# A change to a kernel

A Trainium2 kernel in raw Bass. Each change is traced through the code before it is run; then its result is given, and at the end why.

## The inputs

From the reference program:

~~~python
kernel_name = 'mk_gnn_ffn_d2_gnn_r8_2711c7'
~~~

The reference program's inputs, by name, type and shape:

~~~text
x: float32 [12500, 256]
src: int32 [212500]
dst: int32 [212500]
L0_gnn_W: float32 [256, 256]
L0_gnn_att_src: float32 [4, 64]
L0_gnn_att_dst: float32 [4, 64]
L0_gnn_bias: float32 [256]
L0_ffn_Wr: float32 [256, 8]
L0_ffn_br: float32 [8]
L0_ffn_W1: float32 [8, 256, 256]
L0_ffn_b1: float32 [8, 256]
L0_ffn_g1: float32 [8, 256]
L0_ffn_be1: float32 [8, 256]
L0_ffn_m1: float32 [8, 256]
L0_ffn_v1: float32 [8, 256]
L0_ffn_W2: float32 [8, 256, 256]
L0_ffn_b2: float32 [8, 256]
L0_ffn_g2: float32 [8, 256]
L0_ffn_be2: float32 [8, 256]
L0_ffn_m2: float32 [8, 256]
L0_ffn_v2: float32 [8, 256]
L0_ffn_Wo: float32 [8, 256, 256]
L0_ffn_bo: float32 [8, 256]
L1_gnn_W: float32 [256, 256]
L1_gnn_att_src: float32 [8, 32]
L1_gnn_att_dst: float32 [8, 32]
L1_gnn_bias: float32 [256]
L1_gnn_gamma: float32 [256]
L1_gnn_beta: float32 [256]
L1_ffn_W_gat: float32 [256, 16]
L1_ffn_att_src: float32 [4, 4]
L1_ffn_att_dst: float32 [4, 4]
L1_ffn_b_gat: float32 [16]
L1_ffn_ln_gamma: float32 [16]
L1_ffn_ln_beta: float32 [16]
L1_ffn_W1: float32 [4, 256, 512]
L1_ffn_b1: float32 [4, 512]
L1_ffn_W2: float32 [4, 512, 256]
L1_ffn_b2: float32 [4, 256]
L1_ffn_edge_index: int32 [2, 131072]
~~~

## The kernel

This version passes the check below. Parts that the changes do not touch are left out, as marked.

~~~python
from contextlib import ExitStack
import concourse.bass as bass
from concourse import mybir
ALU = mybir.AluOpType
ACT = mybir.ActivationFunctionType
AX = mybir.AxisListType
F32 = mybir.dt.float32
I32 = mybir.dt.int32
P = 128
NODES, DIM = 12500, 256
NB = -(-NODES // P)
CHUNK = 4
# ... lines 13 to 30 left out
class Ctx:
# ... lines 32 to 46 left out
    def sem(self, name):
        self.sems.append(self.nc.alloc_semaphore(f"{self.stage}_{name}"))
        return self.sems[-1]
def loop(eng, start, stop):
    return eng.bass.Fori(start, stop, engines=(eng.engine,), hint_back_edge=True)
class Link:
    def __init__(self, eng, sem, base=0):
        self.eng, self.sem, self.base, self.n = eng, sem, base, 0
# ... lines 55 to 57 left out
    def __call__(self, ins):
        self.n += 1
        ins.then_inc(self.sem, 1)
        self.eng.wait_ge(self.sem, self.base + self.n)
def make_constants(nc, c):
# ... lines 63 to 67 left out
    filled, shaped = c.sem("filled"), c.sem("shaped")
# ... lines 69 to 85 left out
def sort_keys(nc, K, name, src, dst, keys, tag, own, tables):
# ... lines 87 to 99 left out
    with Ctx(nc, name) as c:
# ... lines 101 to 106 left out
        loaded, numbered, made, stepped, turned, moved = (
            c.sem(n) for n in ("loaded", "numbered", "made", "stepped", "turned", "moved"))
# ... lines 109 to 116 left out
        with nc.Block() as block:
# ... lines 118 to 131 left out
            def _(dve):
# ... lines 133 to 180 left out
                for j in range(1, PB + 1):
                    if j < PB:
                        tables.count(dve, j, 0)
                    for q in range(Q):
                        dve.wait_ge(turned, (j - 1) * 2 * Q + q + 1)
                        (keep, turn), (o_keep, o_turn) = flips(j, across[q][:, :, :]), flips(
                            j, columns(keys[1 - now], q))
                        nc.vector.tensor_copy(o_keep, keep).then_inc(moved, 1)
                        ts(o_turn, turn, -1.0, None, ALU.mult).then_inc(moved, 1)
# ... lines 190 to 227 left out
class FirstTables:
# ... lines 229 to 232 left out
        self.N = table.shape[0] // P // 2
# ... lines 234 to 236 left out
    def place(self, c):
# ... lines 238 to 247 left out
        self.x_in = [c.sem(f"x_in{s}") for s in range(2 * L)]
        self.stored = [c.sem(f"stored{s}") for s in range(self.STORES)]
        (self.counted, self.var_ready, self.sd_ready, self.inverted, self.scaled, self.xn_ready, self.xT_ready,
         self.xT_copied, self.h_ready, self.h_copied) = (c.sem(n) for n in (
# ... lines 252 to 335 left out
    def multiply(self, pe, slot):
        nc, pairs = self.nc, self.pairs[slot]
        def turn(n):
# ... lines 339 to 355 left out
        for n in pairs[0:2]:
            turn(n)
        for n in pairs:
            rows(n)
            if n + 2 in pairs:
                turn(n + 2)
class RouterOrder:
    SLOTS, LOCAL, SEP, PIECES = 6, 4, 32, 7
    def __init__(self, nc, K, c, name, src, dst, sorted_keys, seps, firsts, start, count):
# ... lines 365 to 386 left out
        (self.loaded, self.numbered, self.made, self.stepped, self.turn_ready, self.turned, self.moved, self.emptied,
         self.settled, self.kept, self.firsts_in, self.row_ready, self.seps_in, self.word_ready, self.words_in,
         self.ended, self.start_in) = (c.sem(name + n) for n in (
# ... lines 390 to 427 left out
    def turn(self, pe, banks, count):
# ... lines 429 to 434 left out
    def vector(self, dve, banks):
# ... lines 436 to 492 left out
        for j in range(1, self.PB + 1):
            now = j % 2
            for q, bank in enumerate(banks):
                dve.wait_ge(turned, turns + q + 1)
                (keep, turn), (o_keep, o_turn) = flips(j, bank[:, :, :]), flips(j, columns(keys[now], q))
                nc.vector.tensor_copy(o_keep, keep).then_inc(moved, 1)
                ts(o_turn, turn, -1.0, None, ALU.mult).then_inc(moved, 1)
# ... lines 500 to 577 left out
class EdgeSums:
    G, LAG = 42, 1
    def __init__(self, nc, K, c, cols, H, F, table, sorted_keys, start, count, nodes, made, fill, rsum, endi, has):
# ... lines 581 to 600 left out
        self.rows_in = [c.sem(f"rerows_in{j}") for j in range(2)]
        (self.loaded, self.numbered, self.moved, self.ready, self.began_in, self.ad_in, self.piece, self.diff_ready,
         self.exp_ready, self.piece_done, self.kept) = (c.sem("re" + n) for n in (
# ... lines 604 to 621 left out
        dst, dstf, inner, before = self.dst, self.dstf, self.lone, self.run
# ... lines 623 to 685 left out
    def highs(self, dve, g, col, n, landed):
# ... lines 687 to 700 left out
        dve.wait_ge(*landed)
# ... lines 702 to 731 left out
    def finish(self):
        nc, K, H, W, D, X, NG = self.nc, self.K, self.H, self.W, self.D, self.X, self.NG
        col, n = self.span(NG)
        with Ctx(nc, "rf") as c:
# ... lines 736 to 741 left out
            met, join = c.sb("met", [P, X]), c.sb("join", [P, 3, W])
            merged = c.sb("merged", [P, X])
            (ch, spread, rows_turned, step_ready, step_exp, state_ready, back, met_in, join_ready, join_exp, merge_ready,
             merge_out) = (c.sem(q) for q in (
# ... lines 746 to 820 left out
def edge_layout(nc, K, name, keys, cols, lay, lasts, arena):
    KB = cols // P
    assert keys.shape[1] == cols and KB % 4 == 0
    with Ctx(nc, name) as c:
# ... lines 825 to 833 left out
        before = c.sb("before", [P, 1])
# ... lines 835 to 840 left out
        (numbered, shifted, beside_in, src_ready, src_done, low_ready, low_done, mark_ready, reach_ready, kept, reach_in,
         head_ready, tallied, tally_ready, counted, cont_ready, scaled, turned, taken, stored, ch) = (c.sem(n) for n in (
# ... lines 843 to 849 left out
        here, there, after = nodef[:, 1:cols + 1], nodef[:, 0:cols], nodef[:, 2:cols + 2]
        with nc.Block() as block:
# ... lines 852 to 884 left out
            def _(pe):
                def turn(g):
# ... lines 887 to 897 left out
                for g in range(len(groups) // 2):
                    turn(g)
                pe.wait_ge(mark_ready, 1)
                for g in range(len(groups) // 2, len(groups)):
                    turn(g)
                pe.wait_ge(head_ready, 1)
                for k in range(KB):
                    mm = nc.tensor.matmul(tallyp[:, 0, 0:NB], tiled(srcf)[:, k, :], tiled(pads)[:, k, 0:NB],
                                          start=(k == 0), stop=(k == KB - 1))
                mm.then_inc(tallied, 1)
                pe.wait_ge(tally_ready, 1)
                nc.tensor.matmul(countp[:, 0, 0:NB], upto[:, :], tally[:, :], start=True, stop=True)
                nc.tensor.matmul(countp[:, 1, 0:NB], K["ones"][:, :], tally[:, :], start=True, stop=True)\
                    .then_inc(counted, 1)
            @block.vector
            def _(dve):
                link = Link(dve, ch)
                tt, ts, stt = nc.vector.tensor_tensor, nc.vector.tensor_scalar, nc.vector.scalar_tensor_tensor
                copy = nc.vector.tensor_copy
                ints = keys[:, :].bitcast(I32)
                def take(g):
                    f, k = groups[g]
                    dve.wait_ge(turned, g + 1)
                    copy(views[f][:, k:k + 4, :], turnp[g % 4][:, :, :]).then_inc(taken, 1)
                link(ts(work, ints, NODE_MASK, None, ALU.bitwise_and))
                dve.sem_inc(src_ready, 1)
                link(nc.vector.memset(beside[:, :], 0.0))
                link(copy(beside[:, 1:P + 1], K["ident"][:, :]))
                link(nc.vector.memset(none[:, :], -1.0))
                link(ts(node[:, :], ints, NODE_BITS + 1, NODE_MASK, ALU.arith_shift_right, ALU.bitwise_and))
                link(copy(here, node[:, :]))
                dve.sem_inc(shifted, 1)
                link(ts(last[:, :], tiled(here)[:, :, P - 1], float(NB * P - 1), None, ALU.min))
                dve.sem_inc(reach_ready, 1)
                dve.wait_ge(src_done, 1)
                link(ts(work, node[:, :], P - 1, None, ALU.bitwise_and))
                dve.sem_inc(low_ready, 1)
                link(ts(pads, here, float(NB * P), -4.0 * P, ALU.is_ge, ALU.mult))
                dve.wait_ge(low_done, 1)
                link(stt(out=low, in0=low, scalar=-1.0, in1=pads, op0=ALU.mult, op1=ALU.add))
                dve.sem_inc(mark_ready, 1)
                dve.wait_ge(beside_in, 1)
                link(copy(nodef[:, 0:1], besidep[:, 0, 0:1]))
                link(copy(nodef[:, cols + 1:cols + 2], besidep[:, 0, 1:2]))
                link(nc.vector.memset(nodef[0:1, 0:1], -1.0))
                link(tt(ends[:, :, 0, :], tiled(here), tiled(there), ALU.not_equal))
                link(tt(ends[:, :, 1, :], tiled(here), tiled(after), ALU.not_equal))
                link(nc.vector.tensor_reduce(cont[:, :, :], ends[:, :, :, :], AX.X, ALU.max))
                link(ts(cont[:, :, :], cont[:, :, :], LOW, None, ALU.mult))
                dve.sem_inc(cont_ready, 1)
                for g in range(len(groups) // 2):
                    take(g)
                link(ts(headi[:, 0, :], tiled(node[:, :])[:, :, 0], P - 1, None, ALU.bitwise_and))
                link(ts(headi[:, 1, :], tiled(node[:, :])[:, :, 0], 7, None, ALU.arith_shift_right))
                link(copy(headf[:, :, :], headi[:, :, :]))
                dve.wait_ge(turned, len(groups) // 2)
                for q, t in enumerate((srcf, pads)):
                    link(tt(tiled(t), K["iota"][:, :].unsqueeze(1).to_broadcast([P, KB, P]),
                            headf[:, q, :].unsqueeze(2).to_broadcast([P, KB, P]), ALU.is_equal))
                dve.sem_inc(head_ready, 1)
                dve.wait_ge(numbered, 2)
                link(copy(before[:, :], minus[:, :]))
                link(ts(upto[:, :], K["iota"][:, :], before[:, 0:1], None, ALU.is_gt))
                for g in range(len(groups) // 2, len(groups)):
                    take(g)
                dve.wait_ge(tallied, 1)
                link(copy(tally[:, :], tallyp[:, 0, 0:NB]))
                dve.sem_inc(tally_ready, 1)
                dve.wait_ge(reach_in, 16)
                link(ts(away, reach[:, 0:cols], -1.0, before[:, 0:1], ALU.mult, ALU.add))
                link(ts(away, away, P - 1, None, ALU.bitwise_and))
                link(tt(step, reach[:, 1:cols + 1], reach[:, 0:cols], ALU.subtract))
                link(tt(side[:, :, 1], away, step, ALU.is_ge))
                dve.sem_inc(mark_ready, 1)
                dve.wait_ge(counted, 1)
                link(nc.vector.tensor_tensor_scan(tile[:, :], K["ones"][:, 0:NB], countp[:, 1, 0:NB], -1.0, ALU.mult,
                                                  ALU.add))
                link(tt(tile[:, :], tile[:, :], countp[:, 1, 0:NB], ALU.subtract))
                link(tt(tile[:, :], tile[:, :], countp[:, 0, 0:NB], ALU.add))
                link(copy(tilei[:, :], tile[:, :]))
                link(ts(rank[:, :], tilei[:, :], LOT - 1, None, ALU.bitwise_and))
                link(ts(tilei[:, :], tilei[:, :], 2, 9, ALU.arith_shift_right, ALU.logical_shift_left))
                link(tt(rank[:, :], rank[:, :], tilei[:, :], ALU.bitwise_or))
                assert LOT == 4 and P == 128
                link(tt(lasts, rank[:, :], quadi[:, 0:1].to_broadcast([P, NB]), ALU.bitwise_or))
def sum_messages(nc, K, name, tiles, H, table, lay, sums, room, beside):
# ... lines 984 to 990 stand in the diff
    assert tiles % T == 0 and N % 2 == 1 and H % 4 == 0 and T % BANKS == 0 and LOTS % RING == 0 and LOTS % HELD == 0
    with Ctx(nc, name) as c:
        slot = [room[:, a * T * R:(a + 1) * T * R].rearrange("p (t r) -> p t r", r=R) for a in range(2)]
        now = room[:, 2 * T * R:2 * T * R + HELD * LOT * W].rearrange("p (s w) -> p s w", w=W)
        carried = c.sb("carried", [P, W])
        src = [c.sb(f"src{a}", [P, T], I32) for a in range(2)]
        side = [c.sb(f"side{a}", [P, T, 2]) for a in range(2)]
        mark, keep = ([side[a][:, :, q] for a in range(2)] for q in range(2))
        ends = [c.sb(f"ends{a}", [P, 2, P]) for a in range(2)]
        fm, lm = ([ends[a][:, q, :] for a in range(2)] for q in range(2))
        both_cont = [c.sb(f"cont{a}", [P, T, 2]) for a in range(2)]
        cont = [both_cont[a][:, :, :].rearrange("p t q -> p q t") for a in range(2)]
        to = [c.sb(f"to{q}", [P, LOT, P]) for q in range(RING)]
        inn, innt = c.sb("inn", [P, P]), c.sb("innt", [P, T])
        fill, fwd, ad, bwd = (c.sb(n, [P, G, P]) for n in ("fill", "fwd", "ad", "bwd"))
        score, low = c.sb("score", [P, 2, G, P]), c.sb("low", [P, G, P])
        tails, cin = c.sb("tails", [P, 2, G, T]), c.sb("cin", [P, 2, G, T])
        over = c.sb("over", [P, 2, G, T + 1])
        heads, cinb = c.sb("heads", [P, G, T]), c.sb("cinb", [P, G, T])
        passb = c.sb("passb", [P, G, T + 1])
        fixc = c.sb("fixc", [P, G])
        asrc = c.sb("asrc", [P, 2 * H, T])
        fix = c.sb("fix", [1, H])
        sump = [c.ps(f"sump{j}", [P, 512]) for j in range(BANKS)]
        inp, backp, firstp, fixp = (c.ps(n, [P, 512]) for n in ("inp", "backp", "firstp", "fixp"))
        src_in, meta_in, landed = ([c.sem(f"{n}{a}") for a in range(2)] for n in ("src_in", "meta_in", "landed"))
        (a_turned, d_turned, f_turned, weighed, exp_ready, fix_exp, fix_ready, fixed, corrected, msg_ready, cleared,
         scanned, picked, absolute, to_ready, summed, added, passed) = (c.sem(n) for n in (
             "a_turned", "d_turned", "f_turned", "weighed", "exp_ready", "fix_exp", "fix_ready", "fixed", "corrected",
             "msg_ready", "cleared", "scanned", "picked", "absolute", "to_ready", "summed", "added", "passed"))
        held = [c.sem(f"held{s}") for s in range(HELD)]
        METAS = 1 + P // T + 1
        with nc.Block() as block:
            @block.sync
            def _(sp):
                def load_src(a, k):
                    sp.dma_start(src[a][:, :], lay["srcs"][:, bass.ds(k * T, T)]).then_inc(src_in[a], 16)
                def load_meta(a, k):
                    sp.dma_start(side[a][:, :, :], lay["side"][:, bass.ds(k * T, T), :]).then_inc(meta_in[a], 16)
                    for q in range(P // T):
                        sp.dma_start(ends[a][q * T:(q + 1) * T, :, :].rearrange("t q e -> t (q e)"),
                                     lay["ends"][bass.ds(k * (2 * T * P), 2 * T * P)].rearrange("(t e) -> t e", e=2 * P))\
                          .then_inc(meta_in[a], 16)
                    sp.dma_start(both_cont[a][:, :, :].rearrange("p t q -> p (t q)"),
                                 lay["cont"][bass.ds(k * (2 * T), 2 * T)].partition_broadcast(P))\
                      .then_inc(meta_in[a], 16)
                def again(i, r):
                    a, k = r, i * 2 + r + 2
                    sp.wait_ge(landed[a], i * (16 * T) + 16 * T)
                    load_src(a, k)
                    keep_lots(k - 2)
                    load_meta(a, k)
                def keep_lots(k):
                    for q in range(LOTS):
                        sp.wait_ge(added, k * T + (q + 1) * LOT + BANKS)
                        s = q % HELD
                        sp.dma_start(sums[bass.ds((k * LOTS + q) * P, P), :],
                                     now[:, s * LOT:(s + 1) * LOT, :].rearrange("p u w -> p (u w)"))\
                          .then_inc(held[s], 16)
                for a in range(2):
                    load_src(a, a)
                    load_meta(a, a)
                if beside is not None:
                    beside(sp)
                with loop(sp, 0, N // 2 - 1) as i:
                    for r in range(2):
                        again(i, r)
                again(N // 2 - 1, 0)
                for k in (N - 2, N - 1):
                    keep_lots(k)
                for s in range(HELD):
                    sp.wait_ge(held[s], N * LOTS // HELD * 16)
            @block.gpsimd
            def _(pool):
                def gather(a, u):
                    nc.gpsimd.indirect_dma_start(
                        slot[a][:, u, :], None, table,
                        bass.IndirectOffsetOnAxis(ap=src[a][:, u:u + 1], axis=0)).then_inc(landed[a], 16)
                def again(i, r):
                    pool.wait_ge(src_in[r], i * 16 + 32)
                    for q in range(LOTS):
                        pool.wait_ge(summed, i * (2 * T) + r * T + (q + 1) * LOT + RING * LOT)
                        pool.sem_inc(passed, 1)
                        for u in range(LOT):
                            gather(r, q * LOT + u)
                for a in range(2):
                    pool.wait_ge(src_in[a], 16)
                    pool.sem_inc(passed, 1)
                    for u in range(T):
                        gather(a, u)
                with loop(pool, 0, N // 2 - 1) as i:
                    for r in range(2):
                        again(i, r)
                again(N // 2 - 1, 0)
            @block.scalar
            def _(act):
                def rows_to(a, k, q, turn):
                    act.wait_ge(meta_in[a], turn * (16 * METAS) + 16 * METAS)
                    act.wait_ge(summed, k * T + (q + 1) * LOT)
                    s = q % RING
                    for u in range(LOT):
                        ab = nc.scalar.activation(to[s][:, u, :], K["iota"][:, :], ACT.Abs,
                                                  bias=mark[a][:, q * LOT + u:q * LOT + u + 1])
                    ab.then_inc(absolute, 1)
                    act.wait_ge(absolute, k * LOTS + q + 1)
                    nc.scalar.activation(to[s][:, :, :], to[s][:, :, :], ACT.Relu, bias=K["ones"][:, 0:1], scale=-1.0)\
                      .then_inc(to_ready, 1)
                def weights(a, k):
                    act.wait_ge(d_turned, k + 1)
                    nc.scalar.activation(slot[a][:, :, WC], backp[:, 0:G * P].rearrange("p (h t) -> p t h", t=T),
                                         ACT.Exp).then_inc(exp_ready, 1)
                    act.wait_ge(f_turned, k + 1)
                    nc.scalar.activation(fix[0:1, :], firstp[0:1, 0:G * P].rearrange("p (h t) -> p h t", t=T)[:, :, 0],
                                         ACT.Exp).then_inc(fix_exp, 1)
                def pick(a, k, turn):
                    act.wait_ge(landed[a], turn * (16 * T) + 16 * T)
                    act.wait_ge(weighed, k * STEPS)
                    nc.scalar.copy(asrc[:, :, :], slot[a][:, :, AC].rearrange("p t h -> p h t")).then_inc(picked, 1)
                def early(a, k, turn):
                    rows_to(a, k, 0, turn)
                    weights(a, k)
                    for q in range(1, LOTS // 2 + 1):
                        rows_to(a, k, q, turn)
                def late(a, k, turn):
                    for q in range(LOTS // 2 + 1, LOTS):
                        rows_to(a, k, q, turn)
                act.sem_inc(summed, RING * LOT)
                pick(0, 0, 0)
                early(0, 0, 0)
                with loop(act, 0, N // 2 - 1) as i:
                    pick(1, i * 2 + 1, i)
                    late(0, i * 2, i)
                    early(1, i * 2 + 1, i)
                    pick(0, i * 2 + 2, i + 1)
                    late(1, i * 2 + 1, i)
                    early(0, i * 2 + 2, i + 1)
                pick(1, N - 2, N // 2 - 1)
                late(0, N - 3, N // 2 - 1)
                early(1, N - 2, N // 2 - 1)
                late(1, N - 2, N // 2 - 1)
                pick(0, N - 1, N // 2)
                early(0, N - 1, N // 2)
                late(0, N - 1, N // 2)
            @block.tensor
            def _(pe):
                def turn_in(k):
                    pe.wait_ge(picked, k + 1)
                    for g in range(2 * G):
                        mm = nc.tensor.transpose(inp[:, g * P:(g + 1) * P],
                                                 asrc[:, 4 * g:4 * g + 4, :].rearrange("p h t -> p (h t)"),
                                                 K["ident"][:, :])
                    mm.then_inc(a_turned, 1)
                def turn_back(k):
                    pe.wait_ge(weighed, k * STEPS + 17)
                    for g in range(G):
                        mm = nc.tensor.transpose(backp[:, g * P:(g + 1) * P], low[:, g, :], K["ident"][:, :])
                    mm.then_inc(d_turned, 1)
                    pe.wait_ge(weighed, k * STEPS + 19)
                    for g in range(G):
                        mm = nc.tensor.transpose(firstp[0:1, g * P:(g + 1) * P], fixc[:, g:g + 1], K["ident"][:, :])
                    mm.then_inc(f_turned, 1)
                def correct(k):
                    pe.wait_ge(to_ready, k * LOTS + 1)
# ... lines 1154 to 1156 left out
                def add_up(a, k, u):
                    if u % LOT == 0:
                        pe.wait_ge(to_ready, k * LOTS + u // LOT + 1)
                    pe.wait_ge(msg_ready, k * T + u + 1)
                    pe.wait_ge(added, k * T + u + 1)
                    nc.tensor.matmul(sump[u % BANKS][:, 0:W], to[u // LOT % RING][:, u % LOT, :], slot[a][:, u, 0:W],
                                     start=True, stop=True).then_inc(summed, 1)
                def early(a, k):
                    for u in range(HEAD):
# ... lines 1166 to 1168 left out
                def both(b, a, k):
                    turn_in(k)
                    for u in range(HEAD, T):
                        if u == HEAD + 15:
                            turn_back(k)
                        add_up(b, k - 1, u)
                    early(a, k)
# ... lines 1176 to 1178 left out
                with loop(pe, 0, N // 2 - 1) as i:
                    both(0, 1, i * 2 + 1)
                    both(1, 0, i * 2 + 2)
                both(0, 1, N - 2)
                for u in range(HEAD, T):
# ... lines 1184 to 1187 left out
                for u in range(HEAD, T):
                    add_up(0, N - 1, u)
            @block.vector
            def _(dve):
# ... lines 1192 to 1195 left out
                def weigh(s, a, k, turn):
                    done = lambda n: dve.wait_ge(weighed, k * STEPS + n)
                    halved = lambda n: dve.wait_ge(scanned, k * 5 + n)
                    if s == 0:
                        dve.wait_ge(meta_in[a], turn * (16 * METAS) + 16 * METAS)
# ... lines 1201 to 1237 left out
                    elif s == 5:
# ... lines 1239 to 1241 left out
                        m.then_inc(scanned, 1)
# ... lines 1243 to 1245 left out
                    elif s == 6:
                        halved(1)
                        for g in range(G):
                            m = scan(back(bwd[:, g, :]), back(lm[a]), back(fwd[:, g, :]), LOW, ALU.add, ALU.max)
                        m.then_inc(scanned, 1)
                        done(10)
                        tt(score[:, 0, :, :], inp[:, 0:G * P].rearrange("p (g e) -> p g e", e=P), ad[:, :, :], ALU.add)\
                            .then_inc(weighed, 1)
                    elif s == 7:
                        halved(2)
                        for g in range(G):
                            m = turn32(heads[:, g, :], bwd[:, g, 0:T])
                        m.then_inc(scanned, 1)
                    elif s == 8:
                        halved(3)
                        for g in range(G):
                            m = scan(back(passb[:, g, 0:T]), back(cont[a][:, 1, :]), back(heads[:, g, :]), LOW, ALU.add,
                                     ALU.max)
                        m.then_inc(scanned, 1)
                    elif s == 9:
                        halved(4)
                        for g in range(G):
                            m = turn32(cinb[:, g, :], passb[:, g, 1:T + 1])
                        m.then_inc(scanned, 1)
                    elif s == 10:
                        halved(5)
                        for g in range(G):
                            m = scan(back(bwd[:, g, :]), back(lm[a]), back(fwd[:, g, :]), cinb[:, g, 0:1],
                                     ALU.add, ALU.max)
                        m.then_inc(weighed, 1)
                    elif s == 11:
                        done(12)
                        tt(score[:, 1, :, :], bwd[:, :, :], ad[:, :, :], ALU.add).then_inc(weighed, 1)
                        stt(out=fixc[:, :], in0=cin[:, 0, :, T - 1], scalar=fm[a][:, 0:1], in1=ad[:, :, 0],
                            op0=ALU.add, op1=ALU.add).then_inc(weighed, 1)
                    elif s == 12:
                        done(14)
                        stt(out=wide(score[:, :, :, :]), in0=wide(score[:, :, :, :]), scalar=SLOPE,
                            in1=wide(score[:, :, :, :]), op0=ALU.mult, op1=ALU.max).then_inc(weighed, 1)
                        stt(out=fixc[:, :], in0=fixc[:, :], scalar=SLOPE, in1=fixc[:, :], op0=ALU.mult, op1=ALU.max)\
                            .then_inc(weighed, 1)
                    elif s == 13:
                        done(16)
                        tt(low[:, :, :], score[:, 0, :, :], score[:, 1, :, :], ALU.subtract).then_inc(weighed, 1)
                        tt(fixc[:, :], fixc[:, :], score[:, 1, :, 0], ALU.subtract).then_inc(weighed, 1)
                    elif s == 14:
                        done(18)
                        ts(fixc[:, :], fixc[:, :], FLOOR, None, ALU.max).then_inc(weighed, 1)
                    elif s == 17:
                        dve.wait_ge(fix_exp, k + 1)
                        ts(fix[0:1, :], fix[0:1, :], -1.0, None, ALU.add).then_inc(fix_ready, 1)
                def message(a, k, u):
                    if u == 0:
                        dve.wait_ge(exp_ready, k + 1)
                    m = slot[a][:, u, 0:DIM].rearrange("p (h d) -> p h d", h=H)
                    tt(m, m, slot[a][:, u, WC].unsqueeze(2).to_broadcast([P, H, D]), ALU.mult).then_inc(msg_ready, 1)
                def add(a, k, u):
                    before = now[:, (u - 1) % (HELD * LOT), :]
                    dve.wait_ge(added, k * T + u + BANKS)
                    if u == 0:
                        dve.wait_ge(fixed, k + 1)
                        for cs, w in ((slice(0, DIM), D), (WC, 1)):
                            m = stt(out=carried[:, cs].rearrange("p (h d) -> p h d", h=H),
                                    in0=fixp[:, 0:H].unsqueeze(2).to_broadcast([P, H, w]), scalar=1.0,
                                    in1=before[:, cs].rearrange("p (h d) -> p h d", h=H), op0=ALU.add, op1=ALU.mult)
                        m.then_inc(corrected, 1)
                        dve.wait_ge(corrected, k + 1)
                        before = carried[:, :]
                    if u % LOT == 0:
                        s = u // LOT % HELD
                        if u // LOT < HELD:
                            if not isinstance(k, int) or k > 0:
                                dve.wait_ge(held[s], k * (LOTS // HELD * 16))
                        else:
                            dve.wait_ge(held[s], k * (LOTS // HELD * 16) + 16 * (u // LOT // HELD))
                    dve.wait_ge(summed, k * T + u + 1 + RING * LOT)
                    stt(out=now[:, u % (HELD * LOT), :], in0=before, scalar=keep[a][:, u:u + 1],
                        in1=sump[u % BANKS][:, 0:W], op0=ALU.mult, op1=ALU.add).then_inc(added, 1)
                def early(a, k):
                    for u in range(HEAD):
                        message(a, k, u)
                        if u == 1:
# ... lines 1328 to 1344 stand in the diff
                nc.vector.memset(passb[:, :, T:T + 1], LOW).then_inc(cleared, 1)
                nc.vector.memset(over[:, 0, :, T:T + 1], LOW).then_inc(cleared, 1)
                nc.vector.memset(over[:, 1, :, T:T + 1], 0.0).then_inc(cleared, 1)
                dve.wait_ge(cleared, 3)
                for s in range(HEAD):
# ... lines 1350 to 1358 stand in the diff
                for u in range(T - LEAD, T):
                    add(1, N - 2, u)
                for s in range(HEAD):
                    weigh(s, 0, N - 1, N // 2)
                early(0, N - 1)
                for u in range(HEAD, T):
                    message(0, N - 1, u)
                    add(0, N - 1, u - LEAD)
                for u in range(T - LEAD, T):
                    add(0, N - 1, u)
class Sums:
    def __init__(self, nc, c, sums, lasts, acc):
        self.nc, self.rows, self.lasts, self.acc = nc, sums.rearrange("r (u w) -> (r u) w", u=LOT), lasts, acc
        self.arrived = [c.sem(f"sums_arrived{s}") for s in range(2)]
        self.ready = c.sem("sums_ready")
        self.b, self.n, self.due = 0, 0, [0, 0]
    def fetch(self, pool, blocks):
        s = self.n % 2
        if self.n >= 2:
            pool.wait_ge(self.arrived[s], self.due[s])
        for b in range(self.b, self.b + blocks):
            self.nc.gpsimd.indirect_dma_start(self.acc[:, b, :], None, self.rows,
                                              bass.IndirectOffsetOnAxis(ap=self.lasts[:, b:b + 1], axis=0))\
                .then_inc(self.arrived[s], 16)
        self.b, self.n, self.due[s] = self.b + blocks, self.n + 1, self.due[s] + 16 * blocks
    def fetch_now(self, pool, blocks):
        self.fetch(pool, blocks)
        s = (self.n - 1) % 2
        pool.wait_ge(self.arrived[s], self.due[s])
        pool.sem_inc(self.ready, 1)
    def landed(self, eng, n, blocks):
        eng.wait_ge(self.arrived[n % 2], 16 * blocks * (n // 2 + 1))
def begin(nc, c, x, xp, arena, fill, layers):
    extra = ROWS - NODES
    copied = c.sem("x_copied")
    zero = arena[:, 0:extra * DIM // 100]
    take = extra * DIM // 100
    blank = fill.rearrange("(p c) w -> p (c w)", p=P)
    part = blank.shape[1] // 8
    assert part <= take
    with Ctx(nc, "begin") as s:
        loaded, cleared, ch = s.sem("loaded"), s.sem("cleared"), s.sem("ch")
        work = []
        for w, att_src, att_dst, ws, at in layers:
            F = w.shape[1]
            att, prod = arena[:, take:take + 2 * F], arena[:, take + 2 * F:take + (2 + KC) * F]
            work.append((w, att_src, att_dst, ws, at, F, att.rearrange("p (q f) -> p q f", q=2),
                         prod.rearrange("p (k f) -> p k f", k=KC)))
            take += (2 + KC) * F
        with nc.Block() as block:
            @block.sync
            def _(sp):
                for w, att_src, att_dst, ws, at, F, att, prod in work:
                    sp.dma_start(ws[:, :, at:at + F], w.rearrange("(k p) f -> p k f", p=P)).then_inc(loaded, 16)
                    for q, a in enumerate((att_src, att_dst)):
                        sp.dma_start(att[:, q, :], a.rearrange("h d -> (h d)").partition_broadcast(P))\
                          .then_inc(loaded, 16)
                sp.dma_start(xp[0:NODES, :].rearrange("(a b) d -> a (b d)", a=100),
                             x.rearrange("(a b) d -> a (b d)", a=100)).then_inc(copied, 16)
                sp.wait_ge(cleared, 1)
                sp.dma_start(xp[NODES:ROWS, :].rearrange("(a b) d -> a (b d)", a=100), zero[0:100, :])\
                  .then_inc(copied, 16)
                for q in range(8):
                    sp.dma_start(blank[:, q * part:(q + 1) * part], zero[:, 0:part]).then_inc(copied, 16)
            @block.vector
            def _(dve):
                link = Link(dve, ch)
                nc.vector.memset(zero, 0.0).then_inc(cleared, 1)
                dve.wait_ge(loaded, 16 * 3 * len(work))
                for w, att_src, att_dst, ws, at, F, att, prod in work:
                    H = att_src.shape[0]
                    for q, o in ((0, 0 if at else F), (1, at + F if at else F + H)):
                        link(nc.vector.tensor_tensor(prod, ws[:, :, at:at + F],
                                                     att[:, q, :].unsqueeze(1).to_broadcast([P, KC, F]), ALU.mult))
                        link(nc.vector.tensor_reduce(ws[:, :, o:o + H], prod.rearrange("p k (h d) -> p k h d", h=H),
                                                     AX.X, ALU.add))
    return copied, 160
def node_tables(nc, K, name, xin, ws, table, bias):
    N, XS, HS = NB // 2, 4, 4
    assert NB % 2 == 0
    C, TW = ws.shape[2], table.shape[1]
    with Ctx(nc, name) as c:
# ... lines 1441 to 1452 left out
        (var_ready, sd_ready, scaled, off_ready, xn_ready, xT_ready, xT_copied, h_ready, h_copied, counted, more_in,
         blank) = (
            c.sem(n) for n in ("var_ready", "sd_ready", "scaled", "off_ready", "xn_ready", "xT_ready", "xT_copied",
                               "h_ready", "h_copied", "counted", "more_in", "blank"))
        x_in = [c.sem(f"x_in{s}") for s in range(XS)]
        stored = [c.sem(f"stored{s}") for s in range(HS)]
        xv = xin.rearrange("(b p) d -> p b d", p=P)
        tv = table.rearrange("(b p) d -> p b d", p=P)
        with nc.Block() as block:
# ... lines 1462 to 1544 left out
            def _(pe):
                def turn(n):
# ... lines 1547 to 1561 left out
                turn(0)
                for n in range(N):
                    if n + 1 < N:
                        turn(n + 1)
# ... lines 1566 to 1573 left out
def finish_and_route(nc, K, name, acc, H, xin, xout, gamma, ws, table, keep, arena, sums, start, count, fill):
    D = DIM // H
    N, R, AHEAD, LATE = NB // 2, 4, 10, 8
    C, TW = ws.shape[2], table.shape[1]
    assert NB % 2 == 0 and TW == C
    with Ctx(nc, name) as c:
        rden = c.sb("rden", [P, NB, H])
        begins, starti = c.sb("begins", [P, NB]), c.sb("starti", [P, NB], I32)
        dest = c.sem("dest")
# ... lines 1583 to 1597 left out
        (par_in, inverted, divided, counted, var_ready, sd_ready, scaled, off_ready, normed, gained, done,
         counted2, var2_ready, sd2_ready, scaled2, off2_ready, xn_ready, xT_ready, xT_copied, h_ready, h_copied,
         kept, placed) = (c.sem(n) for n in (
# ... lines 1601 to 1603 left out
        x_in = [c.sem(f"x_in{s}") for s in range(R)]
        stored = [c.sem(f"stored{s}") for s in range(R)]
# ... lines 1606 to 1609 left out
        with nc.Block() as block:
# ... lines 1611 to 1685 left out
            def _(pe):
                def turn(n):
# ... lines 1688 to 1704 left out
                turn(0)
                for n in range(N):
                    if n + 1 < N:
                        turn(n + 1)
                    multiply(n)
            @block.vector
            def _(dve):
                tt, stt = nc.vector.tensor_tensor, nc.vector.scalar_tensor_tensor
                def invert(n):
                    sums.landed(dve, n, 2)
# ... lines 1715 to 1779 left out
def normalise(nc, K, dve, link, x, stats, mv, sd, rstd, xn, var_ready, sd_ready, passed, count, J):
# ... lines 1781 to 1783 left out
    dve.sem_inc(passed, 1)
# ... lines 1785 to 1792 left out
def mixing_weights(nc, c, name, arena, wr, br, w1, b1, bn1, w2, b2, bn2, wo, bo):
# ... lines 1794 to 1796 left out
    w = {"wrs": c.sb(f"{name}wrs", [P, KC, NE]), "brs": c.sb(f"{name}brs", [P, NE]), "bos": c.sb(f"{name}bos", [NE, DIM]),
         "par": c.sb(f"{name}par", [P, 2, 5, NE * KC]), "w_in": c.sem(f"{name}w_in"), "big_in": [c.sem(f"{name}big_in{q}") for q in range(3)],
# ... lines 1799 to 1814 left out
def mix_experts(nc, K, name, acc, H, bias, xin, xout, beta, lifted, w, order, spare, sums):
# ... lines 1816 to 1822 left out
    with Ctx(nc, name) as c:
# ... lines 1824 to 1838 left out
        (par_ready, root_ready, x_in, var_ready, sd_ready, xn_ready, xT_ready, xT_copied, logits_ready,
         scores_ready, exp_ready, wgt_ready, wT_ready, wT_copied, h1_ready, h1_done, h2_ready, h2_done, y_ready,
         y_used, x_used, ysum_ready, stored, passed, ch, normalised, bias_in, raised,
         lifted_out) = (c.sem(n) for n in (
             "par_ready", "root_ready", "x_in", "var_ready", "sd_ready", "xn_ready", "xT_ready", "xT_copied",
             "logits_ready", "scores_ready", "exp_ready", "wgt_ready", "wT_ready", "wT_copied", "h1_ready", "h1_done",
             "h2_ready", "h2_done", "y_ready", "y_used", "x_used", "ysum_ready", "stored", "passed",
# ... lines 1846 to 1848 left out
        with nc.Block() as block:
# ... lines 1850 to 1898 left out
            def _(act):
# ... lines 1900 to 1912 left out
                def step(i, J, later):
                    act.wait_ge(scores_ready, i + 1)
                    nc.scalar.activation(wgt[:, 0:J, :], wgt[:, 0:J, :], ACT.Exp).then_inc(exp_ready, 1)
                    for e in range(NE):
# ... lines 1917 to 1923 left out
                        if e == 1 and later:
                            root(i + 1, later)
                    if later:
                        copy_xT(i + 1, later)
# ... lines 1928 to 1934 left out
            def _(pe):
                pe.wait_ge(w_in, 16 * w["loads"])
                def turn(i, J=CHUNK):
# ... lines 1938 to 1951 left out
                def step(i, J, later, level=None):
# ... lines 1953 to 1974 left out
                    for e in range(NE):
# ... lines 1976 to 1981 left out
                        elif later:
                            if level is not None:
                                pe.wait_ge(order.emptied, level + 1)
                            turn(i + 1, later)
# ... lines 1986 to 1996 left out
                        if level is not None and e in (0, 5):
                            order.turn(pe, tp, level * 2 + (1 if e == 0 else 2))
                turn(0)
# ... lines 2000 to 2010 left out
            def _(dve):
# ... lines 2012 to 2024 left out
                def normal(i, J=CHUNK):
# ... lines 2026 to 2037 left out
                    normalise(nc, K, dve, link, rows, stats, mv, sd, rstd, xn, var_ready, sd_ready, passed, i + 1,
                              J).then_inc(xn_ready, 1)
                    assert link.n == XLINKS
                def step(i, J, later, looped=False):
# ... lines 2042 to 2062 left out
                    dve.sem_inc(passed, 1)
                    dve.wait_ge(y_used, now(1))
                    for e in range(NE):
# ... lines 2066 to 2076 left out
                        if e == 0 and later:
                            normal(i + 1, later)
# ... lines 2079 to 2094 left out
def expert_weights(nc, c, name, arena, w1, b1, w2, b2):
# ... lines 2096 to 2101 left out
    w = {"w1s": parts[0].rearrange("p (e k h) -> p e k h", e=NE, k=KC),
         "w2s": parts[1].rearrange("p (e k h) -> p e k h", e=NE, k=HC),
         "b2s": parts[2].rearrange("p (e d) -> p e d", e=NE), "b1s": c.sb(f"{name}b1s", [P, NE * HC]),
         "w_in": c.sem(f"{name}w_in"), "rest": arena[:, at:]}
# ... lines 2106 to 2115 left out
def expert_outputs(nc, K, name, xin, z, w, edges, room):
# ... lines 2117 to 2125 left out
    with Ctx(nc, name) as c:
# ... lines 2127 to 2134 left out
        names = ("x_in", "var_ready", "sd_ready", "xn_ready", "xT_ready", "xT_copied", "h_ready", "h_done",
                 "y_ready", "y_used", "z_ready", "z_free", "stored", "passed", "ch")
        (x_in, var_ready, sd_ready, xn_ready, xT_ready, xT_copied, h_ready, h_done, y_ready, y_used, z_ready,
         z_free, stored, passed, ch) = (c.sem(n) for n in names)
        xv = xin.rearrange("(b p) d -> p b d", p=P)
        zv = z.rearrange("(b p) f -> p b f", p=P)
        with nc.Block() as block:
            @block.sync
            def _(sp):
                sp.dma_start(x[:, :, :], xv[:, 0:CHUNK, :]).then_inc(x_in, 16)
                edges.load_keys(sp)
                def step(i, J, later, g=None):
                    if later:
                        sp.wait_ge(xn_ready, i + 1)
                        sp.dma_start(x[:, 0:later, :], xv[:, bass.ds(i * CHUNK + CHUNK, later), :]).then_inc(x_in, 16)
# ... lines 2150 to 2173 left out
            def _(act):
# ... lines 2175 to 2183 left out
                def step(i, J, later, g=None):
                    for e in range(NE):
# ... lines 2186 to 2190 left out
                        if e == 1 and later:
                            root(i + 1, later)
                        if e == 2 and g is not None:
                            edges.weigh(act, g, edges.G)
                    if later:
                        copy_xT(i + 1, later)
# ... lines 2197 to 2207 left out
            def _(pe):
                def turn(i, J=CHUNK):
# ... lines 2210 to 2221 left out
                def step(i, J, later):
# ... lines 2223 to 2225 left out
                    for e in range(NE):
                        if e + 1 < NE:
                            hidden(i, e + 1, J)
                        elif later:
                            turn(i + 1, later)
# ... lines 2231 to 2240 left out
                turn(0)
# ... lines 2242 to 2246 left out
            def _(dve):
# ... lines 2248 to 2251 left out
                def normal(i, J=CHUNK):
                    link = Link(dve, ch, i * LINKS)
                    dve.wait_ge(x_in, i * 16 + 16)
                    normalise(nc, K, dve, link, x, stats, mv, sd, rstd, xn, var_ready, sd_ready, passed, i + 1,
# ... lines 2256 to 2258 left out
                def step(i, J, later, g=None, pair=None, half=0):
                    Q = J // 2
                    for e in range(NE):
# ... lines 2262 to 2269 left out
                        if e == 0 and later:
                            normal(i + 1, later)
# ... lines 2272 to 2286 left out
def choose_and_sum(nc, K, name, rsum, endi, has, H, NE, asn, adn, hn, bias, gamma, beta, xin, z, out, arena):
    F, X = H * NE, 2 * H + H * NE
    PARTS = ((0, 8), (8, 24), (24, 56), (56, NB))
    N, XS, YS, DS, LATE = NB // 2, 12, 4, 2, 2
    REST = NODES - (NB - 1) * P
    assert NB % 2 == 0 and REST > 0 and all(a % 2 == 0 for a, _ in PARTS)
    with Ctx(nc, name) as c:
# ... lines 2294 to 2311 left out
        (par_in, score_ready, own_ready, var_ready, sd_ready, top_ready, exp_ready, ch, gated, spread_ready, begun, summed,
         done) = (
            c.sem(n) for n in ("par_in", "score_ready", "own_ready", "var_ready", "sd_ready", "top_ready",
                               "exp_ready", "ch", "gated", "spread_ready", "begun", "summed", "done"))
        sums_in = [c.sem(f"sums_in{q}") for q in range(len(PARTS))]
        x_in = [c.sem(f"x_in{s}") for s in range(XS)]
        stored = [c.sem(f"stored{s}") for s in range(YS)]
        xv, zv = xin.rearrange("(b p) d -> p b d", p=P), z.rearrange("(b p) f -> p b f", p=P)
        ov = out[0:(NB - 2) * P, :].rearrange("(b p) d -> p b d", p=P)
        with nc.Block() as block:
            @block.sync
            def _(sp):
                for q, a in enumerate((bias, gamma, beta)):
                    sp.dma_start(par[:, q, :], a.partition_broadcast(P)).then_inc(par_in, 16)
                for n in range(N):
                    s = n % XS
                    if n >= XS:
                        sp.wait_ge(begun, n - XS + 1)
                        sp.wait_ge(summed, n - XS + 1)
# ... lines 2331 to 2340 left out
            def _(pe):
                for n in range(N):
# ... lines 2343 to 2351 left out
                    mm.then_inc(summed, 1)
            @block.scalar
            def _(act):
# ... lines 2355 to 2372 left out
                def widen(part, n):
                    act.wait_ge(gated, part + 1)
                    if n >= DS:
                        act.wait_ge(summed, n - DS + 1)
# ... lines 2377 to 2392 left out
            def _(dve):
# ... lines 2394 to 2469 left out
                def add(n):
# ... lines 2471 to 2473 left out
                    dve.wait_ge(summed, n + 1)
# ... lines 2475 to 2587 left out
~~~

## The check

Each version is built for the chip and then run in the instruction-level simulator with its race detector on. The run must end, and the outputs must be finite and agree with the reference within bounds. A version can fail by a data race, a semaphore race, a deadlock, NaN or inf, wrong values, a read of memory that it has not written, or a refusal by the build. The simulator fills memory that was never written with NaN and refuses most reads of bytes that still belong to an earlier tile. The race detector takes semaphore waits and drains, with what follows from them, as order. Queue order serves between TensorE's matmuls and transposes, except in the row-tile case below; on another engine it does not order a compute instruction's write after an earlier compute instruction's read, whatever the distance. It also counts as data races, when nothing orders them, two engines on one PSUM bank and 32-partition quadrant, reads included; two matmuls from different row tiles of one tiling mode into one bank and quadrant; and two Pool instructions in which different Q7 cores both read or both write the same 16 partitions, the cores being counted from each operand's start partition. A wait on an engine's compute instruction covers its earlier compute instructions. Most reads of SBUF or PSUM bytes last written under another tensor's name are refused, padding included.

## Change 1, to the kernel above

~~~diff
--- before.py
+++ after.py
@@ -984,7 +984,7 @@
     W, R, D, G, T = DIM + H, DIM + 2 * H, DIM // H, H // 4, SPAN
     N = tiles // T
     LOTS, LEAD, BANKS, RING = T // LOT, 4, 4, 4
-    HEAD = T // 2
+    HEAD, FOLLOW = T // 2, 12
     STEPS = 19
     WC, AC = slice(DIM, DIM + H), slice(DIM, DIM + 2 * H)
     HELD = 4
@@ -1328,17 +1328,20 @@
                             weigh(17, a, k, None)
                         if u >= LEAD:
                             add(a, k, u - LEAD)
-                def both(o, a, k, turn):
+                def both(o, a, k, turn, later):
+                    follow = lambda u: dve.wait_ge(landed[o], later * (16 * T) + 16 * (FOLLOW + u))
                     for s in range(HEAD):
                         weigh(s, a, k, turn)
                         message(o, k - 1, HEAD + s)
                         add(o, k - 1, HEAD - LEAD + s)
                     for u in range(LEAD):
+                        follow(u)
                         message(a, k, u)
                         if u == 1:
                             weigh(17, a, k, None)
                         add(o, k - 1, T - LEAD + u)
                     for u in range(LEAD, HEAD):
+                        follow(u)
                         message(a, k, u)
                         add(a, k, u - LEAD)
                 nc.vector.memset(now[:, HELD * LOT - 1, :], 0.0).then_inc(added, BANKS)
@@ -1350,9 +1353,9 @@
                     weigh(s, 0, 0, 0)
                 early(0, 0)
                 with loop(dve, 0, N // 2 - 1) as i:
-                    both(0, 1, i * 2 + 1, i)
-                    both(1, 0, i * 2 + 2, i + 1)
-                both(0, 1, N - 2, N // 2 - 1)
+                    both(0, 1, i * 2 + 1, i, i + 1)
+                    both(1, 0, i * 2 + 2, i + 1, i + 1)
+                both(0, 1, N - 2, N // 2 - 1, N // 2)
                 for u in range(HEAD, T):
                     message(1, N - 2, u)
                     add(1, N - 2, u - LEAD)
~~~

### Trace

1. The diff, hunk by hunk.
   - Hunk 1: `HEAD, FOLLOW = T // 2, 12` adds a Python constant. No buffer is touched.
   - Hunk 2: `both` gains an argument `later` and a lambda `follow(u)`, which is `dve.wait_ge(landed[o], later * (16 * T) + 16 * (FOLLOW + u))`. It is called before `message(a, k, u)` for u in 0..LEAD-1 and again for u in LEAD..HEAD-1. Semaphores `landed[0]` and `landed[1]` gain a waiter on the vector engine.
   - Hunk 3: the three calls of `both` pass `i + 1`, `i + 1` and `N // 2`.
   - No tile, PSUM bank, shape or operand changes.

2. Constants. `turn32` acts on blocks of T columns, and the tensor code tests `u == HEAD + 15` inside `range(HEAD, T)`, so T = 32 and HEAD = 16 fit. `assert LOT == 4` gives LOT = 4, so LOTS = 8. LEAD, BANKS and RING are each 4. The waits therefore ask for `later*512 + 16*(12+u)`, u = 0..15: offsets 192, 208, ..., 432, that is, 12 to 27 of the 32 gathers of one chunk.

3. Who increments `landed`? Only `gather(a, u)`, an indirect DMA on the Pool queue with `.then_inc(landed[a], 16)`. The prologue issues 32 gathers per slot, so use 0 brings each semaphore to 512. Then `again(i, r)` issues 32 more into slot r for chunk 2i+r+2, four after each wait on `summed`. The use index of that chunk on its slot is i+1.

4. Does `later` name the right chunk?
   - First trip, i = 0: `both(0, 1, 1, 0, 1)` waits for `landed[0]` >= 512+192 = 704, inside chunk 2, issued by `again(0, 0)`. `both(1, 0, 2, 1, 1)` waits on `landed[1]` inside chunk 3, issued by `again(0, 1)`.
   - Middle trip, i = 5: 6*512+192 on `landed[0]` is chunk 12, which `again(5, 0)` issues, and on `landed[1]` chunk 13.
   - Last loop trip, i = N//2-2: `landed[1]` use N//2-1 is chunk N-2, issued by the last loop `again(i, 1)`.
   - Tail: `landed[0]` use N//2 is chunk N-1, issued by `again(N // 2 - 1, 0)`.
   All targets exist, so no wait asks for more than is ever added.

5. Can the new wait close a cycle through `summed`? In `both(0, 1, 2i+1, ...)`, before `follow(0)` the vector engine has run `add(0, 2i, u)` up to u = HEAD-LEAD+15 = 27. That add waited for `summed` covering 28 rows of tile 2i. Pool lot q needs (q+1)*4 rows, so lots 0..6, 28 gathers, are already permitted. `follow(15)` needs 27 <= 28. The count is met without any later tensor work.

6. Pool also waits `src_in[r] >= i*16 + 32`. That load is issued by `again(i, 0)` on the sync queue, after `keep_lots(2i-1)` and `load_meta(1, 2i+1)` of the preceding call. `keep_lots(2i-1)` needs `added` for all of tile 2i-1; those adds finished in the u < LEAD loop of the previous `both` (for the first trip nothing precedes it). Then `sp.wait_ge(landed[0], i*512+512)` needs chunk 2i, whose gathers depend on tile 2i-2. Nothing there waits for the vector engine past `follow(0)`. Earlier gathers in Pool order, chunk 2i+1, depend on tile 2i-1, summed already. No deadlock follows from the printed lines.

7. Does the next use of the slot contaminate the count? Chunk 2i+4 on slot 0 cannot start until tile 2i+2 has been summed, much later than `follow(15)`. So the wait is met only by gathers of the intended chunk.

8. Is the threshold within the chunk met by a definite set of increments? At `follow(0)` of the first trip, Pool may have issued gathers 0..27 into slot 0, all adding 16 to `landed[0]`. Between them Pool waits only on `summed`, never on `landed`. So nothing orders gather 12's completion after gather 11's. The Trainium skill's DMA page says that two DMAs through the same engine are not ordered in their writes, that the 16 engines finish independently, and that two DMAs in flight sharing one semaphore let a later one's early increments fill an earlier one's count.

9. With numbers: value 704 needs 192 increments of the second use. With 28 gathers in flight, 448 increments are possible, and any 192 of them satisfy the wait: twelve whole gathers, or fragments of all 28. The same holds for 720, 736 and so on; even u = 4, offset 256, falls at a lot boundary only in issue order, because lots 4..6 may already be in flight. Different increments can meet each of these sixteen waits.

10. Does some line close that ordering? The original waits on `landed` ask for totals, `turn*(16*T) + 16*T`, where all issued increments are required and the next use is held back by `summed`. Likewise `meta_in` waits for all METAS loads, and `held[s]` has one outstanding store per slot. `Sums.fetch` first waits `arrived[s]` for everything due before reusing it. The new partial counts share none of these properties, and no wait stands between gathers of one lot.

11. Does the wait guard data? `message(a, k, u)` and `add` touch slot `a`, `now` and `sump`, while the gathers write slot `o`. Slot `o` rows u >= 28 are still read by the tensor engine under the old `summed` guard. The wait is thus only pacing, so values and memory order are unchanged; no data race or wrong value arises. The ambiguity concerns the semaphore itself, which the check's race detector covers.

12. Weighing. Deadlock, out-of-range counts and data hazards close on steps 4 to 7 and 11. What remains is the partial wait on `landed[o]`, reached on the first `both`, with several unordered gathers sharing the semaphore. The forecast is a semaphore race at the first `follow`. The doubt left is whether the detector treats gathers of one Pool queue as completing in order.

Verdict before the run: it fails with a semaphore race (chance of passing: 20 in 100).

### Result

The version failed with a semaphore race.

~~~text
SemaphoreRace: DVE (I-5445) waits for semaphore $112 g0sm_landed0 >= 704, which can be met by Pool (I-3496) (incremented it to 528), Pool (I-3499) (incremented it to 544), Pool (I-3502) (incremented it to 560), Pool (I-3505) (incremented it to 576), Pool (I-3512) (incremented it to 592), Pool (I-3515) (incremented it to 608), Pool (I-3518) (incremented it to 624), Pool (I-3521) (incremented it to 640), Pool (I-3528) (incremented it to 656), Pool (I-3531) (incremented it to 672), Pool (I-3534) (incremented it to 688), Pool (I-3537) (incremented it to 704) and also by Pool (I-3560) (incremented it to 784), Pool (I-3563) (incremented it to 800), Pool (I-3566) (incremented it to 816), Pool (I-3569) (incremented it to 832), Pool (I-3576) (incremented it to 848), Pool (I-3579) (incremented it to 864), Pool (I-3582) (incremented it to 880), Pool (I-3585) (incremented it to 896), Pool (I-3592) (
~~~

## Trying a fix

Steps 8 and 9 found this: DVE's wait for `g0sm_landed0 >= 704` can be met by Pool increments 528 to 704 or those from 784 onward (message cut). Each lot needs its own semaphore, so that every `follow` wait requires a lot's full count.

~~~diff
--- before.py
+++ after.py
@@ -1014,5 +1014,6 @@
         sump = [c.ps(f"sump{j}", [P, 512]) for j in range(BANKS)]
         inp, backp, firstp, fixp = (c.ps(n, [P, 512]) for n in ("inp", "backp", "firstp", "fixp"))
-        src_in, meta_in, landed = ([c.sem(f"{n}{a}") for a in range(2)] for n in ("src_in", "meta_in", "landed"))
+        src_in, meta_in = ([c.sem(f"{n}{a}") for a in range(2)] for n in ("src_in", "meta_in"))
+        landed = [[c.sem(f"landed{a}_{q}") for q in range(LOTS)] for a in range(2)]
         (a_turned, d_turned, f_turned, weighed, exp_ready, fix_exp, fix_ready, fixed, corrected, msg_ready, cleared,
          scanned, picked, absolute, to_ready, summed, added, passed) = (c.sem(n) for n in (
@@ -1037,5 +1038,6 @@
                 def again(i, r):
                     a, k = r, i * 2 + r + 2
-                    sp.wait_ge(landed[a], i * (16 * T) + 16 * T)
+                    for q in range(LOTS):
+                        sp.wait_ge(landed[a][q], i * (16 * LOT) + 16 * LOT)
                     load_src(a, k)
                     keep_lots(k - 2)
@@ -1066,5 +1068,5 @@
                     nc.gpsimd.indirect_dma_start(
                         slot[a][:, u, :], None, table,
-                        bass.IndirectOffsetOnAxis(ap=src[a][:, u:u + 1], axis=0)).then_inc(landed[a], 16)
+                        bass.IndirectOffsetOnAxis(ap=src[a][:, u:u + 1], axis=0)).then_inc(landed[a][u // LOT], 16)
                 def again(i, r):
                     pool.wait_ge(src_in[r], i * 16 + 32)
@@ -1104,5 +1106,6 @@
                                          ACT.Exp).then_inc(fix_exp, 1)
                 def pick(a, k, turn):
-                    act.wait_ge(landed[a], turn * (16 * T) + 16 * T)
+                    for q in range(LOTS):
+                        act.wait_ge(landed[a][q], turn * (16 * LOT) + 16 * LOT)
                     act.wait_ge(weighed, k * STEPS)
                     nc.scalar.copy(asrc[:, :, :], slot[a][:, :, AC].rearrange("p t h -> p h t")).then_inc(picked, 1)
@@ -1330,5 +1333,8 @@
                             add(a, k, u - LEAD)
                 def both(o, a, k, turn, later):
-                    follow = lambda u: dve.wait_ge(landed[o], later * (16 * T) + 16 * (FOLLOW + u))
+                    def follow(u):
+                        first = 0 if u == 0 else -(-(FOLLOW + u - 1) // LOT)
+                        for q in range(first, -(-(FOLLOW + u) // LOT)):
+                            dve.wait_ge(landed[o][q], later * (16 * LOT) + 16 * LOT)
                     for s in range(HEAD):
                         weigh(s, a, k, turn)
~~~

Each wait now needs all 64 increments of a lot's use, and the next use of that lot follows through `summed`. `follow` rounds up to lots 0 to 2, then 3, 4, 5 and 6, which 28 summed rows already permit, so no cycle appears. The 14 extra semaphores must fit the pool, and a left-out line that waits on `landed[a]` would break the build; both seem unlikely. Chance of passing: 85 in 100.

The patched version passed the check.

The run confirms that full counts per lot close the race, and the build shows that the forecast's guess about left-out waits on `landed[a]` held. The patched version was not run on a chip. It cures the fault and keeps the pacing on landings. It gives up the step of one gather: `follow(1)` waits for 16 gathers instead of 13, `follow(13)` for 28 instead of 25. No other printed wait needs mending.

## Why change 1 failed

The deciding rule comes from the message, and the Trainium skill's DMA page agrees: DMAs in flight finish independently, so a count below the total of those sharing a semaphore does not tell which have landed. Before the change the printed waits on `landed` asked for the whole chunk, 16 * T.

On a chip the failing version's wait could pass at varying moments, but it guards no row being gathered. By the code only the checker objects (not run).

The trace in hindsight. The forecast was right. Steps 8 and 9 decided it.

Step 9's "With 28 gathers in flight, 448 increments are possible" is too low. Before `follow(0)`, message 31 and add 27 have been issued; once add 27 completes, `added` lets the matmul of row 31 go, so all 32 gathers may be out: 512. Step 8's "gathers 0..27" has the same limit.

Step 7's "cannot start until tile 2i+2 has been summed" is too strong: the first lot needs four of its rows. Its conclusion holds. Step 10's "share none of these properties" is too strong as well: by step 7 the next use is held back by `summed` for the partial waits too; what they lack is that all issued increments are required.

T = 32 in step 2 was inferred, since SPAN is not printed; 528 and 704 fit it. The doubt over gathers on one Pool queue is settled: the checker does not take their completions as ordered. The patched version leaves that as it is and asks for every increment of a lot instead.

To carry over. When a change adds a wait for part of a batch of DMAs that share one semaphore, check whether more of the batch can be in flight than the threshold counts. To pace on landings, give each part its own semaphore and wait for its full count; to pace on issue alone, count with increments made by the issuing engine.
